# A change to a kernel

A Trainium2 kernel in raw Bass. Each change is traced through the code before it is run; then its result is given, and at the end why.

## The inputs

From the reference program:

~~~python
kernel_name = 'mk_gnn_resnorm_d1_gnn_r64_f66c49'
_drawn_inputs = setup_inputs
def setup_inputs(seed: int=0):
    np.random.seed(seed)
    _w = jnp.asarray
    def _rec_inputs():
        import jax
        import jax.numpy as jnp
        _gk = jax.random.key(seed)
        x = -0.000202 + 1 * jax.random.normal(jax.random.fold_in(_gk, 1), (100000, 128), jnp.float32)
        src = jax.random.randint(jax.random.fold_in(_gk, 2), (25000,), 0, 100000, jnp.int32)
        dst = jax.random.randint(jax.random.fold_in(_gk, 3), (25000,), 0, 100000, jnp.int32)
        _o = jnp.argsort(dst, stable=True)
        src = src[_o]
        dst = dst[_o]
        return (x, src, dst)
    x, src, dst = _rec_inputs()
    def _L0_gnn_setup():
        import jax, jax.numpy as jnp
        import numpy as np
        N_NODES = 50000
        N_EDGES = 12500
        H = 128
        T = 2
        key = jax.random.key(seed)
        ks = jax.random.split(key, 8)
        s = 0.05
        return {'h': jax.random.normal(ks[0], (N_NODES, H), jnp.float32), 'edges': jax.random.randint(ks[1], (N_EDGES, 2), 0, N_NODES, jnp.int64), 'W_msg': jax.random.normal(ks[2], (T, 2 * H, 2 * H), jnp.float32) * s, 'b_msg': jax.random.normal(ks[3], (T, 2 * H), jnp.float32) * s, 'W_ih': jax.random.normal(ks[4], (T, 3 * H, 2 * H), jnp.float32) * s, 'W_hh': jax.random.normal(ks[5], (T, 3 * H, H), jnp.float32) * s, 'b_ih': jax.random.normal(ks[6], (T, 3 * H), jnp.float32) * s, 'b_hh': jax.random.normal(ks[7], (T, 3 * H), jnp.float32) * s}
    _L0_gnn_all = _L0_gnn_setup()
    _L0_gnn_in = {k: v for k, v in _L0_gnn_all.items() if k in ('W_msg', 'b_msg', 'W_ih', 'W_hh', 'b_ih', 'b_hh')}
    del _L0_gnn_all
    return {'x': x, 'src': src, 'dst': dst, 'L0_gnn_W_msg': _L0_gnn_in['W_msg'], 'L0_gnn_b_msg': _L0_gnn_in['b_msg'], 'L0_gnn_W_ih': _L0_gnn_in['W_ih'], 'L0_gnn_W_hh': _L0_gnn_in['W_hh'], 'L0_gnn_b_ih': _L0_gnn_in['b_ih'], 'L0_gnn_b_hh': _L0_gnn_in['b_hh']}
def setup_inputs(seed=0):
    import zlib
    import numpy as np
    out = dict(_drawn_inputs(seed))
    spreads = {}
    factors = {'L0_gnn_b_msg': 6.613, 'L0_gnn_b_ih': 5.745, 'L0_gnn_b_hh': 8.0}
    for name, (base, spread) in spreads.items():
        noise = np.random.default_rng([zlib.crc32(name.encode()), seed]).standard_normal(out[name].shape)
        drawn = base * np.exp(spread * noise) if base else spread * noise
        out[name] = jnp.asarray(drawn.astype(out[name].dtype))
    for name, factor in factors.items():
        out[name] = (out[name] * factor).astype(out[name].dtype)
    return out
~~~

## The kernel

This version passes the check below. Parts that the changes do not touch are left out, as marked.

~~~python
from contextlib import ExitStack
import concourse.bass as bass
from concourse import mybir
P = 128
TILES = 4
SLOTS = P * TILES
# ... lines 7 to 13 stand in the diff
F32 = mybir.dt.float32
BF16 = mybir.dt.bfloat16
I32 = mybir.dt.int32
ALU = mybir.AluOpType
ACT = mybir.ActivationFunctionType
def build(nc, x, src, dst, W_msg, b_msg, W_ih, W_hh, b_ih, b_hh, out):
    N, H = x.shape
    E = src.shape[0]
    assert H == P and W_msg.shape[0] == 2
# ... lines 23 to 40 stand in the diff
        def sb(name, shape, dt=F32):
            return ctx.enter_context(nc.sbuf_tensor(name, shape, dt))
        def sem(name):
            return ctx.enter_context(nc.semaphore(name))
# ... lines 45 to 48 left out
        h_table = nc.dram_tensor("h_table", [N, P], F32, kind="Internal").ap()
        xd_spill = nc.dram_tensor("xd_spill", [NB, P, SLOTS], F32, kind="Internal").ap()
        rows_d = nc.dram_tensor("rows_d", [3, EP], BF16, kind="Internal").ap()
        deg_d = nc.dram_tensor("deg_d", [1, EP], F32, kind="Internal").ap()
# ... lines 53 to 58 stand in the diff
        hT = [sb(f"hT{k}", [P, SLOTS]) for k in range(2)]
        rz = [sb(f"rz{k}", [P, 2, 2 * P]) for k in range(2)]
# ... lines 61 to 67 left out
        stage = [sb(f"stage{k}", [P, 2 * TILES], I32) for k in range(RING)]
        stage_out = [sb(f"stage_out{k}", [P, TILES], I32) for k in range(WIDE)]
        WA = [sb(f"WA{t}", [P, 3 * P]) for t in range(2)]
        WD = [sb(f"WD{t}", [P, 3 * P]) for t in range(2)]
        WH = [sb(f"WH{t}", [P, 3 * P]) for t in range(2)]
        WB = [sb(f"WB{t}", [96, GATES], BF16) for t in range(2)]
        ident = sb("ident", [P, P])
        sel = sb("sel", [P, 3])
        eps_col = sb("eps_col", [P, 1])
        st = [sb(f"st{k}", [P, LN_ROWS, 6]) for k in range(2)]
        small = [sb(f"small{k}", [P, 8, LN_ROWS]) for k in range(2)]
        pad_idx = sb("pad_idx", [1, 2 * P], I32)
        psS = [ctx.enter_context(nc.psum_tensor(f"psS{k}", [P, SLOTS], F32)) for k in range(2)]
        psD = [ctx.enter_context(nc.psum_tensor(f"psD{k}", [P, SLOTS], F32)) for k in range(2)]
        psG = [ctx.enter_context(nc.psum_tensor(f"psG{k}", [P, 2, GATES], F32)) for k in range(2)]
# ... lines 83 to 86 left out
        def over_h1(cols, dt=F32):
# ... lines 88 to 129 left out
        staged = sem("staged")
# ... lines 131 to 133 left out
        carry_in = sem("carry_in")
        deg_ready = sem("deg_ready")
# ... lines 136 to 143 stand in the diff
                self.turned = sem(f"turned_{p}")
                self.scan_a = sem(f"scan_a_{p}")
# ... lines 146 to 150 left out
                self.npre_done = sem(f"npre_done_{p}")
                self.tanh_done = sem(f"tanh_done_{p}")
# ... lines 153 to 166 stand in the diff
        sct_staged = sem("sct_staged")
        scattered = sems("scattered", RING)
        staged2 = sem("staged2")
        xd_in = sems("xd_in", RING)
# ... lines 171 to 179 left out
        final_out = sems("final_out", WIDE)
        block = ctx.enter_context(nc.Block())
        def known(b):
# ... lines 183 to 204 stand in the diff
        def cols(b):
            return bass.ds(b * SLOTS, SLOTS)
# ... lines 207 to 210 left out
        def ln_p(s):
            return LN_TAIL_P if known(s) and s == LN_FULL else P
        @block.sync
        def _(sp):
# ... lines 215 to 250 left out
            def rows_load(R, b, u):
                k = u % RING
                if at_least(b, RING):
                    sp.wait_ge(R.gated, 2 * (b - RING) + 2)
                sp.dma_start(same[k][:, :], rows_d[0:1, cols(b)].broadcast_to([P, SLOTS]))\
                  .then_inc(R.rows_in[k], 16)
                for r in (1, 2):
                    sp.dma_start(degl[k][32 * (r - 1):32 * (r - 1) + 3, :],
# ... lines 259 to 271 stand in the diff
                sp.dma_start(lnbuf[k][0:ln_p(s)], ln_rows(x, s)).then_inc(ln_in[k], 16)
# ... lines 273 to 308 stand in the diff
                if at_least(b, RING):
                    sp.wait_ge(y_done, 2 * (b - RING) + 2)
                sp.dma_start(lnbuf[2][:, k * TILES:(k + 1) * TILES, :],
                             xd_spill[bass.ds(b, 1)].rearrange("a p (t f) -> (a p) t f", t=TILES))\
                  .then_inc(xd_in[k], 16)
# ... lines 314 to 321 stand in the diff
            nc.gpsimd.memset(pad_idx[:, P:2 * P], 0).then_inc(pad_set, 1)
# ... lines 323 to 326 left out
            nc.gpsimd.memset(eps_col[:, :], EPS).then_inc(consts, 1)
            def gather(buf, table, idx, k, done):
                for t in range(TILES):
                    nc.gpsimd.indirect_dma_start(
                        out=buf[:, t * P:(t + 1) * P], out_offset=None, in_=table,
                        in_offset=bass.IndirectOffsetOnAxis(ap=idx[:, k * TILES + t:k * TILES + t + 1], axis=0),
                    ).then_inc(done, 16)
            def scatter(table, buf, idx, t0, done):
                for t in range(TILES):
                    nc.gpsimd.indirect_dma_start(
                        out=table, out_offset=bass.IndirectOffsetOnAxis(ap=idx[:, t:t + 1], axis=0),
# ... lines 338 to 365 stand in the diff
                    wait_apart(pool, R2.turned, b - RING + 1)
                gather(srcbuf[u % RING], h_table, stage[u % RING], 0, R2.src_in[u % RING])
            def scatter_2(b, u):
                wait_apart(pool, out_staged, b + 1)
# ... lines 370 to 382 stand in the diff
                pool.wait_ge(final_out[u], (BODIES + (u == 0)) * 16 * TILES)
        @block.tensor
        def _(pe):
            pe.wait_ge(consts, 2)
            pe.wait_ge(idx_f, 1)
            for k, f in enumerate((f_idx[2], f_node, f_out)):
                for c in range(2):
                    last = nc.tensor.transpose(psG[k % 2][:, k // 2, c * P:(c + 1) * P], f[:, c * P:(c + 1) * P],
                                               ident[:, :])
            last.then_inc(idx_t, 1)
            pe.wait_ge(ends_ready, 1)
            pe.wait_ge(idx_ready, 1)
            for k, f in enumerate((f_local, f_head)):
                for c in range(2):
                    last = nc.tensor.matmul(psS[0][0:1, (2 * k + c) * P:(2 * k + c + 1) * P],
                                            f[:, c * P + P - 1:c * P + P], ident[:, :], start=True, stop=True)
            last.then_inc(ends_row, 1)
# ... lines 400 to 403 left out
            last.then_inc(carry_in, 1)
# ... lines 405 to 414 left out
            last.then_inc(w_t, 1)
            pe.wait_ge(w_tc, 1)
            pe.wait_ge(bm_ready, 1)
            for t in range(2):
# ... lines 419 to 424 left out
                for c in range(2):
                    last = nc.tensor.matmul(psG[t][0:96, 1, 0:3 * P], bm_rep[t][:, c, :], wihT[t][:, c, :],
                                            start=(c == 0), stop=(c == 1))
            last.then_inc(w_c, 1)
# ... lines 429 to 436 stand in the diff
                    nc.tensor.transpose(psS[v][:, t * P:(t + 1) * P], srcbuf[k][:, t * P:(t + 1) * P], ident[:, :])
                for t in range(TILES):
                    last = nc.tensor.transpose(psD[v][:, t * P:(t + 1) * P], dstbuf[k][:, t * P:(t + 1) * P],
                                               ident[:, :])
                last.then_inc(R.turned, 1)
            def gates(R, w, b, u, i):
# ... lines 443 to 449 stand in the diff
                        pe.wait_ge(R.npre_done, q - 1)
                    for t in range(2):
                        c = slice((2 * g + t) * P, (2 * g + t + 1) * P)
                        G = psG[g][:, t, :]
# ... lines 454 to 456 left out
                        last = nc.tensor.matmul(G[:, P:4 * P], hT[v][:, c], WH[w][:, :], start=False, stop=True)
                    last.then_inc(R.gated, 1)
# ... lines 459 to 469 stand in the diff
            for t in range(2):
                nc.scalar.activation(wihT[t][:, 0, :], psS[t][:, 0:3 * P], ACT.Copy)
                nc.scalar.activation(wihT[t][:, 1, :], psD[t][:, 0:3 * P], ACT.Copy)
                last = nc.scalar.activation(WH[t][:, :], psG[t][:, 0, 0:3 * P], ACT.Copy)
            last.then_inc(w_tc, 1)
            def evac(R, b, u):
                act.wait_ge(R.turned, b + 1)
                if at_least(b, 2):
                    act.wait_ge(R.gated, 2 * (b - 1))
                nc.scalar.activation(hT[u % 2][:, :], psD[u % 2][:, :], ACT.Copy).then_inc(R.hT_ready, 1)
            def sigmoids(R, b, g):
                q = 2 * b + g
                act.wait_ge(R.gated, q + 1)
                if at_least(b, 1):
                    act.wait_ge(R.updated, q - 1)
                nc.scalar.activation(rz[g][:, :, :], psG[g][:, :, P:3 * P], ACT.Sigmoid).then_inc(R.rz_ready, 1)
# ... lines 486 to 545 stand in the diff
                nc.scalar.activation(dstbuf[u % RING][:, :], h1[:, cols(b)], ACT.Copy)\
                  .then_inc(R2.dst_in[u % RING], 1)
            def f_sqrt(b, v):
                act.wait_ge(f_w, b + 1)
                nc.scalar.activation(small[v][:, 4, 0:TILES], small[v][:, 3, 0:TILES], ACT.Sqrt,
                                     bias=eps_col[:, :], scale=0.25).then_inc(f_sd, 1)
            def f_apply(b, u):
                act.wait_ge(f_coef, b + 1)
                y, v = y_rows(u), u % 2
                for t in range(TILES):
                    last = nc.scalar.activation(y[:, t, :], y[:, t, :], ACT.Identity,
# ... lines 557 to 563 stand in the diff
            def step_2(b, u, i):
                if at_least(b, 1):
# ... lines 566 to 572 left out
                if not known(b) or b + RING - 2 <= LAST and b >= 1:
                    load_h(b + RING - 2, u + RING - 2)
# ... lines 575 to 582 stand in the diff
            f_apply(LAST, 0)
        @block.vector
        def _(dve):
# ... lines 586 to 593 left out
            last = nc.vector.memset(ones_f, 1.0)
# ... lines 595 to 614 left out
            nc.vector.scalar_tensor_tensor(out=f_out, in0=f_same, scalar=SKIP, in1=f_node,
                                           op0=ALU.mult, op1=ALU.add).then_inc(idx_f, 1)
# ... lines 617 to 621 left out
            def stage_idx(b, u, ready, scat=False):
                d, a = (stage_out, slice(2, 3)) if scat else (stage, slice(0, 2))
                nc.vector.tensor_copy(d[u][:, :].rearrange("p (b k t) -> p b k t", b=1, t=TILES),
                                      idx_all[:, bass.ds(b, 1), a, :]).then_inc(ready, 1)
# ... lines 626 to 637 left out
            nc.vector.tensor_tensor_scan(carry[0:1, 1:2 * P + 1], ends[0:1, 2 * P:4 * P], ends[0:1, 0:2 * P], 0.0,
                                         ALU.mult, ALU.add).then_inc(carry_row, 1)
# ... lines 640 to 648 left out
            nc.vector.tensor_tensor(b_lo, f_deg, b_hi, ALU.subtract).then_inc(deg_ready, 1)
# ... lines 650 to 653 left out
            last.then_inc(bm_ready, 1)
# ... lines 655 to 657 left out
            for t in range(2):
# ... lines 659 to 677 left out
                last = nc.vector.scalar_tensor_tensor(out=WB[t][:, :], in0=part[t][2][0:96, :],
                                                      scalar=sel[0:96, 2:3], in1=pick[t][1][0:96, :],
                                                      op0=ALU.mult, op1=ALU.add)
# ... lines 681 to 687 stand in the diff
                if at_least(b, 1):
                    dve.wait_ge(R.scan_a, b)
                nc.vector.tensor_tensor_scan(aT[v][:, :], same[u % RING][:, :], psS[v][:, :],
                                             aT[1 - v][:, SLOTS - 1:SLOTS], ALU.mult, ALU.add).then_inc(R.scan_a, 1)
            def scan_dst(R, b, u):
                v = u % 2
                dve.wait_ge(R.hT_ready, b + 1)
                if R is R1:
                    if at_least(b, 1):
                        dve.wait_ge(R.scanned, b)
                    nc.vector.tensor_tensor_scan(dhT[v][:, :], same[u % RING][:, :], psD[v][:, :],
                                                 dhT[1 - v][:, SLOTS - 1:SLOTS], ALU.mult, ALU.add)\
                      .then_inc(R.scanned, 1)
                else:
                    nc.vector.tensor_tensor(dhT[v][:, :], deg_rep[u % RING], psD[v][:, :], ALU.mult)\
                      .then_inc(R.scanned, 1)
            def candidate(R, b, g):
                dve.wait_ge(R.rz_ready, 2 * b + g + 1)
                nc.vector.tensor_tensor(npre[g][:, :, :], rz[g][:, :, 0:P], psG[g][:, :, 3 * P:4 * P],
                                        ALU.mult).then_inc(R.rh_done, 1)
# ... lines 708 to 724 stand in the diff
                return h1[:, bass.ds(b * SLOTS + g * 2 * P, 2 * P)].rearrange("p (t f) -> p t f", t=2)
            def moments(v, n, rows, bn, total, w):
                S, T = small[v], st[v]
                dve.wait_ge(bn[0], bn[1])
                nc.vector.tensor_tensor(S[0:n, 0, 0:rows], T[0:n, 0:rows, 1], T[0:n, 0:rows, 4], ALU.add)
                nc.vector.tensor_tensor(S[0:n, 1, 0:rows], T[0:n, 0:rows, 1], T[0:n, 0:rows, 4], ALU.subtract)
                nc.vector.tensor_tensor(S[0:n, 2, 0:rows], T[0:n, 0:rows, 2], T[0:n, 0:rows, 5], ALU.add)\
                  .then_inc(total[0], 1)
                dve.wait_ge(total[0], 2 * total[1] - 1)
                nc.vector.tensor_tensor(S[0:n, 1, 0:rows], S[0:n, 1, 0:rows], S[0:n, 1, 0:rows], ALU.mult)\
                  .then_inc(total[0], 1)
# ... lines 736 to 816 stand in the diff
            for k in range(2):
# ... lines 818 to 829 stand in the diff
                nc.vector.tensor_tensor(y[:, 2 * g:2 * g + 2, :], hout[g][:, :, :],
                                        lnbuf[2][:, TILES * k + 2 * g:TILES * k + 2 * g + 2, :], ALU.add)\
                  .then_inc(y_done, 1)
            def y_stats(b, u, g):
                dve.wait_ge(y_done, 2 * b + g + 1)
                for t in (2 * g, 2 * g + 1):
                    last = nc.vector.bn_stats(st[u % 2][:, t, :], y_rows(u)[:, t, :])
                if g == 1:
                    last.then_inc(f_bn, 1)
# ... lines 839 to 841 left out
            def finish(b, v):
                S = small[v]
                dve.wait_ge(f_sd, b + 1)
                nc.vector.reciprocal(S[:, 5, 0:TILES], S[:, 4, 0:TILES]).then_inc(f_rs, 1)
                dve.wait_ge(f_rs, b + 1)
                nc.vector.scalar_tensor_tensor(out=S[:, 7, 0:TILES], in0=S[:, 0, 0:TILES], scalar=-0.5,
                                               in1=S[:, 5, 0:TILES], op0=ALU.mult, op1=ALU.mult).then_inc(f_coef, 1)
# ... lines 849 to 855 stand in the diff
                stage_idx(b, u, out_staged, scat=True)
                if more:
# ... lines 858 to 869 left out
                if at_least(b, 1):
                    finish(b - 1, (u - 1) % 2)
# ... lines 872 to 879 stand in the diff
            finish(LAST, 0)
# ... lines 881 to 896 left out
~~~

## The check

Each version is built for the chip and then run in the instruction-level simulator with its race detector on. The run must end, and the outputs must be finite and agree with the reference within bounds. A version can fail by a data race, a semaphore race, a deadlock, NaN or inf, wrong values, a read of memory that it has not written, or a refusal by the build. The simulator fills memory that was never written with NaN and refuses most reads of bytes that still belong to an earlier tile.

## Change 1, to the kernel above

~~~diff
--- before.py
+++ after.py
@@ -7,7 +7,7 @@
 RING = 4
 WIDE = 8
 LAG = 4
-APPLY_LAG = 7
+SCT_LAG = 2
 LN_ROWS = 16
 SKIP = float(1 << 20)
 EPS = 1e-5
@@ -23,18 +23,26 @@
     NB = -(-E // SLOTS)
     NT = NB * TILES
     EP = NB * SLOTS
-    BODIES = (NB - 1) // WIDE
-    assert NB == BODIES * WIDE + 1 and BODIES >= 4
     LAST = NB - 1
+    BODIES1 = LAST // RING
+    BODIES = LAST // WIDE
+    assert NB == BODIES1 * RING + 1 == BODIES * WIDE + 1
+    HALF = BODIES1 // 2
+    FIRST_B = HALF * RING
+    assert HALF >= 2 and BODIES1 - HALF >= 3 and SCT_LAG <= RING
     LN_FULL = N // (P * LN_ROWS)
     LN_TAIL_P = (N - LN_FULL * P * LN_ROWS) // LN_ROWS
     assert LN_TAIL_P * LN_ROWS + LN_FULL * P * LN_ROWS == N and 0 < LN_TAIL_P < P
-    LN_1A = 4 * BODIES
-    LN_BODIES = (LN_FULL - LN_1A) // 4
-    assert LN_1A + 4 * LN_BODIES == LN_FULL and LN_BODIES == BODIES
-    COPY = -(-N // (NB * 16)) * 16
-    COPY_LAST = N - COPY * LAST
-    assert 0 < COPY_LAST <= COPY
+    assert LN_FULL == 2 * (LAST - FIRST_B) == LAST
+    CHUNKS = 2 * FIRST_B
+    COPY = N // (CHUNKS * 16) * 16
+    COPY_REST = N - COPY * CHUNKS
+    assert 0 < COPY_REST < COPY and COPY_REST % 16 == 0
+    LN_STEPS = 14
+    assert LN_STEPS < LN_ROWS
+    GUESS = float(0x5f3759df - (1 << 30) - (1 << 22))
+    STAGED_IN_LOOP = 2 * (LAST - 2 - FIRST_B) + 1
+    assert STAGED_IN_LOOP == LAST - 3
     GATES = 4 * P
     ctx = ExitStack()
     with ctx:
@@ -53,6 +61,7 @@
         h1 = sb("h1", [P, EP])
         srcbuf = [sb(f"srcbuf{k}", [P, SLOTS]) for k in range(RING)]
         dstbuf = [sb(f"dstbuf{k}", [P, SLOTS]) for k in range(RING)]
+        sctbuf = [sb(f"sctbuf{k}", [P, SLOTS]) for k in range(RING)]
         lnbuf = [sb(f"lnbuf{k}", [P, LN_ROWS, P]) for k in range(4)]
         aT = [sb(f"aT{k}", [P, SLOTS]) for k in range(2)]
         dhT = [sb(f"dhT{k}", [P, SLOTS]) for k in range(2)]
@@ -136,8 +145,10 @@
         deg_out = sem("deg_out")
         spilled = sems("spilled", RING)
         copied = sems("copied", 2)
+        rest_copied = sem("rest_copied")
         class Round:
-            def __init__(self, p):
+            def __init__(self, p, wide):
+                self.wide = wide
                 self.src_in = sems(f"src_in_{p}_", RING)
                 self.dst_in = sems(f"dst_in_{p}_", RING)
                 self.rows_in = sems(f"rows_in_{p}_", RING)
@@ -153,14 +164,11 @@
                 self.diff_done = sem(f"diff_done_{p}")
                 self.zd_done = sem(f"zd_done_{p}")
                 self.updated = sem(f"updated_{p}")
-        R1, R2 = Round("1"), Round("2")
+        R1, R2 = Round("1", RING), Round("2", WIDE)
         ln_in = sems("ln_in", 4)
         ln_out = sems("ln_out", 4)
         ln_bn = sem("ln_bn")
-        ln_sum = sem("ln_sum")
-        ln_w = sem("ln_w")
-        ln_sd = sem("ln_sd")
-        ln_rs = sem("ln_rs")
+        ln_chain = sem("ln_chain")
         ln_coef = sem("ln_coef")
         ln_done = sem("ln_done")
         h1_staged = sem("h1_staged")
@@ -183,22 +191,27 @@
             return isinstance(b, int)
         def at_least(b, n):
             return not known(b) or b >= n
-        def bodies(eng, step):
-            for u in range(WIDE):
-                step(u, u, 0)
-            with eng.Fori(1, BODIES - 1) as i:
-                for u in range(WIDE):
-                    step(i * WIDE + u, u, i)
-            for u in range(WIDE):
-                step((BODIES - 1) * WIDE + u, u, BODIES - 1)
-        def ln_bodies(eng, step):
-            for k in range(4):
-                step(LN_1A + k, k, BODIES)
-            with eng.Fori(1, LN_BODIES) as j:
-                for k in range(4):
-                    step(j * 4 + LN_1A + k, k, j + BODIES)
-        def uses(u, i):
-            return i * (WIDE // RING) + u // RING
+        def body(step, wide, i):
+            for u in range(wide):
+                step(i * wide + u, u, i)
+        def bodies(eng, step, wide, first, n, peel_last=True):
+            body(step, wide, first)
+            with eng.Fori(first + 1, first + n - (1 if peel_last else 0)) as i:
+                body(step, wide, i)
+            if peel_last:
+                body(step, wide, first + n - 1)
+        def round_1(eng, step_a, step_b):
+            bodies(eng, step_a, RING, 0, HALF, False)
+            bodies(eng, step_b, RING, HALF, BODIES1 - HALF)
+            step_b(LAST, 0, BODIES1)
+        def round_2(eng, step):
+            bodies(eng, step, WIDE, 0, BODIES)
+            step(LAST, 0, BODIES)
+        def uses(R, u, i):
+            return i * (R.wide // RING) + u // RING
+        def stream(b, u, i, g):
+            q = (b - FIRST_B) * 2 + g
+            return q, (2 * u + g) % 4, (i - HALF) * 2 + u // 2
         def wait_apart(eng, semaphore, value):
             eng.wait_ge(semaphore, value)
             eng.sem_inc(sp_steps if eng.engine == mybir.EngineType.SP else pool_steps, 1)
@@ -259,13 +272,13 @@
                                  rows_d[r:r + 1, cols(b)].broadcast_to([3, SLOTS])).then_inc(R.rows_in[k], 16)
                 if R is R2:
                     sp.dma_start(deg_rep[k], deg_d[:, cols(b)].broadcast_to([P, SLOTS])).then_inc(R.rows_in[k], 16)
-            def copy_chunk(b, u):
-                if at_least(b, 2):
-                    wait_apart(sp, copied[u % 2], (b - (u % 2)) * 8)
-                n = COPY_LAST if known(b) and b == LAST else COPY
-                sp.dma_start(h_table[bass.ds(b * COPY, n), :].rearrange("(a r) f -> a (r f)", a=16),
-                             x[bass.ds(b * COPY, n), :].rearrange("(a r) f -> a (r f)", a=16))\
-                  .then_inc(copied[u % 2], 16)
+            def copy_chunks(b):
+                for g in range(2):
+                    if at_least(b, 1):
+                        wait_apart(sp, copied[g], b * 16)
+                    sp.dma_start(h_table[bass.ds((b * 2 + g) * COPY, COPY), :].rearrange("(a r) f -> a (r f)", a=16),
+                                 x[bass.ds((b * 2 + g) * COPY, COPY), :].rearrange("(a r) f -> a (r f)", a=16))\
+                      .then_inc(copied[g], 16)
             def ln_load(s, k, before):
                 if not known(before) or before > 0:
                     wait_apart(sp, ln_out[k], before * 16)
@@ -273,36 +286,36 @@
             def ln_store(s, k):
                 sp.wait_ge(ln_done, s + 1)
                 sp.dma_start(ln_rows(out, s), lnbuf[k][0:ln_p(s)]).then_inc(ln_out[k], 16)
-            def step(b, u, i):
+            def spill(b, u, i):
+                sp.wait_ge(R1.dst_in[u % RING], (uses(R1, u, i) + 1) * 16 * TILES)
+                sp.dma_start(xd_spill[bass.ds(b, 1)].rearrange("a p f -> (a p) f"),
+                             dstbuf[u % RING][:, :]).then_inc(spilled[u % RING], 16)
+            def step_a(b, u, i):
+                rows_load(R1, b + 2, u + 2)
+                spill(b, u, i)
+                copy_chunks(b)
+            def step_b(b, u, i):
                 if not known(b) or b + 2 <= LAST:
                     rows_load(R1, b + 2, u + 2)
-                copy_chunk(b, u)
-                if u % 2 == 1 and (not known(b) or b // 2 + 1 < LN_1A):
-                    ln_load(4 * i + u // 2 + 1, (u // 2 + 1) % 4, i + (u == WIDE - 1))
-                if u % 2 == 0 and at_least(b, 6):
-                    ln_store(4 * i + u // 2 - 3, (u // 2 + 1) % 4)
-                sp.wait_ge(R1.dst_in[u % RING], (uses(u, i) + 1) * 16 * TILES)
-                sp.dma_start(xd_spill[bass.ds(b, 1)].rearrange("a p f -> (a p) f"),
-                             dstbuf[u % RING][:, :]).then_inc(spilled[u % RING], 16)
+                spill(b, u, i)
+                for g in range(2):
+                    q, k, before = stream(b, u, i, g)
+                    if at_least(b, FIRST_B + 1):
+                        ln_store(q - 2, (k + 2) % 4)
+                    if not known(q) or q + 2 <= LN_FULL:
+                        ln_load(q + 2, (k + 2) % 4, before + (k >= 2))
             rows_load(R1, 0, 0)
             rows_load(R1, 1, 1)
+            sp.dma_start(h_table[CHUNKS * COPY:N, :].rearrange("(a r) f -> a (r f)", a=16),
+                         x[CHUNKS * COPY:N, :].rearrange("(a r) f -> a (r f)", a=16)).then_inc(rest_copied, 16)
             ln_load(0, 0, 0)
-            bodies(sp, step)
-            step(LAST, 0, BODIES)
-            for g in range(LN_1A - 2, LN_1A):
-                ln_store(g, g % 4)
-            def step_b(s, k, before):
-                ln_load(s, k, before)
-                if at_least(s, LN_1A + 2):
-                    ln_store(s - 2, (k + 2) % 4)
-            ln_bodies(sp, step_b)
-            step_b(LN_FULL, 0, BODIES + LN_BODIES)
-            ln_store(LN_FULL - 1, 3)
+            ln_load(1, 1, 0)
+            round_1(sp, step_a, step_b)
             ln_store(LN_FULL, 0)
             for u in range(RING):
-                sp.wait_ge(spilled[u], (uses(0, BODIES) + (u == 0)) * 16)
+                sp.wait_ge(spilled[u], (BODIES1 + (u == 0)) * 16)
             for k in range(4):
-                sp.wait_ge(ln_out[k], (BODIES + LN_BODIES + (k == 0)) * 16)
+                sp.wait_ge(ln_out[k], (LN_FULL // 4 + (k == 0)) * 16)
             sp.wait_ge(R1.updated, 2 * NB)
             def xd_load(b, u):
                 k = u % RING
@@ -314,8 +327,7 @@
             def step_2(b, u, i):
                 rows_load(R2, b, u)
                 xd_load(b, u)
-            bodies(sp, step_2)
-            step_2(LAST, 0, BODIES)
+            round_2(sp, step_2)
         @block.gpsimd
         def _(pool):
             nc.gpsimd.memset(pad_idx[:, 0:P], -1).then_inc(pad_set, 1)
@@ -338,28 +350,41 @@
                         in_=buf[:, (t0 + t) * P:(t0 + t + 1) * P], in_offset=None,
                         bounds_check=N - 1, oob_is_err=False,
                     ).then_inc(done, 16)
-            def step(b, u, i):
-                k = u % RING
+            def gather_src(b, u):
                 wait_apart(pool, staged, b + 1)
                 if at_least(b, RING):
                     wait_apart(pool, R1.turned, b - RING + 1)
-                gather(srcbuf[k], x, stage[k], 0, R1.src_in[k])
+                gather(srcbuf[u % RING], x, stage[u % RING], 0, R1.src_in[u % RING])
+            def gather_dst(b, u, i):
+                k = u % RING
                 if at_least(b, RING):
                     wait_apart(pool, R1.updated, 2 * (b - RING) + 2)
-                    wait_apart(pool, spilled[k], uses(u, i) * 16)
+                    wait_apart(pool, spilled[k], uses(R1, u, i) * 16)
                 gather(dstbuf[k], x, stage[k], 1, R1.dst_in[k])
-            bodies(pool, step)
-            step(LAST, 0, BODIES)
-            pool.wait_ge(copied[0], (LAST // 2 + 1) * 16)
-            pool.wait_ge(copied[1], (LAST // 2) * 16)
+            def scatter_1(q, k):
+                wait_apart(pool, sct_staged, q + 1)
+                wait_apart(pool, h1_staged, q + 1)
+                scatter(h_table, sctbuf[k], stage_out[k], 0, scattered[k])
+            def step_a(b, u, i):
+                gather_src(b, u)
+                gather_dst(b, u, i)
             def step_b(b, u, i):
-                wait_apart(pool, sct_staged, b + 1)
-                wait_apart(pool, h1_staged, b + 1)
-                scatter(h_table, srcbuf[u % RING], stage_out[u % RING], 0, scattered[u % RING])
-            bodies(pool, step_b)
-            step_b(LAST, 0, BODIES)
-            for u in range(RING):
-                pool.wait_ge(scattered[u], (uses(0, BODIES) + (u == 0)) * 16 * TILES)
+                if known(b) and b == FIRST_B + SCT_LAG:
+                    for g in range(2):
+                        pool.wait_ge(copied[g], FIRST_B * 16)
+                    pool.wait_ge(rest_copied, 16)
+                gather_src(b, u)
+                q, k, _ = stream(b, u, i, 0)
+                if at_least(b, FIRST_B + SCT_LAG):
+                    scatter_1(q - 2 * SCT_LAG, (k - 2 * SCT_LAG) % 4)
+                gather_dst(b, u, i)
+                if at_least(b, FIRST_B + SCT_LAG):
+                    scatter_1(q + 1 - 2 * SCT_LAG, (k + 1 - 2 * SCT_LAG) % 4)
+            round_1(pool, step_a, step_b)
+            for j in range(2 * (LAST - FIRST_B - SCT_LAG) + 2, NB):
+                scatter_1(j, j % 4)
+            for k in range(4):
+                pool.wait_ge(scattered[k], (LAST // 4 + (k == 0)) * 16 * TILES)
             def gather_2(b, u):
                 wait_apart(pool, staged2, b + 1)
                 if at_least(b, RING):
@@ -370,13 +395,12 @@
                 wait_apart(pool, f_done, b + 1)
                 scatter(out, y_rows(u).rearrange("p r f -> p (r f)"), stage_out[u], 0, final_out[u])
             for k in range(4):
-                pool.wait_ge(ln_out[k], (BODIES + LN_BODIES + (k == 0)) * 16)
+                pool.wait_ge(ln_out[k], (LN_FULL // 4 + (k == 0)) * 16)
             def step_2(b, u, i):
                 gather_2(b, u)
                 if at_least(b, LAG):
                     scatter_2(b - LAG, (u - LAG) % WIDE)
-            bodies(pool, step_2)
-            step_2(LAST, 0, BODIES)
+            round_2(pool, step_2)
             for b in range(LAST - LAG + 1, LAST + 1):
                 scatter_2(b, b % WIDE)
             for u in range(WIDE):
@@ -429,8 +453,8 @@
             pe.wait_ge(w_ready, 1)
             def turn(R, b, u, i, dst_n):
                 k, v = u % RING, u % 2
-                pe.wait_ge(R.src_in[k], (uses(u, i) + 1) * 16 * TILES)
-                pe.wait_ge(R.dst_in[k], (uses(u, i) + 1) * dst_n)
+                pe.wait_ge(R.src_in[k], (uses(R, u, i) + 1) * 16 * TILES)
+                pe.wait_ge(R.dst_in[k], (uses(R, u, i) + 1) * dst_n)
                 if at_least(b, 2):
                     pe.wait_ge(R.scanned, b - 1)
                 for t in range(TILES):
@@ -443,7 +467,7 @@
                 v = u % 2
                 pe.wait_ge(R.scanned, b + 1)
                 pe.wait_ge(R.hT_ready, b + 1)
-                pe.wait_ge(R.rows_in[u % RING], (uses(u, i) + 1) * (48 if R is R1 else 64))
+                pe.wait_ge(R.rows_in[u % RING], (uses(R, u, i) + 1) * (48 if R is R1 else 64))
                 for g in range(2):
                     q = 2 * b + g
                     if at_least(b, 1):
@@ -459,11 +483,11 @@
             for R, w, dst_n in ((R1, 0, 16 * TILES), (R2, 1, 1)):
                 def step(b, u, i):
                     if not known(b) or b < LAST:
-                        turn(R, b + 1, (u + 1) % WIDE, i + (u == WIDE - 1), dst_n)
+                        turn(R, b + 1, (u + 1) % R.wide, i + (u == R.wide - 1), dst_n)
                     gates(R, w, b, u, i)
                 turn(R, 0, 0, 0, dst_n)
-                bodies(pe, step)
-                step(LAST, 0, BODIES)
+                bodies(pe, step, R.wide, 0, LAST // R.wide)
+                step(LAST, 0, LAST // R.wide)
         @block.scalar
         def _(act):
             act.wait_ge(w_t, 1)
@@ -486,60 +510,45 @@
             def tanhs(R, b, g):
                 act.wait_ge(R.npre_done, 2 * b + g + 1)
                 nc.scalar.activation(nn[g][:, :, :], npre[g][:, :, :], ACT.Tanh).then_inc(R.tanh_done, 1)
-            def ln_sqrt(s, v):
-                act.wait_ge(ln_w, s + 1)
-                nc.scalar.activation(small[v][0:ln_p(s), 4, :], small[v][0:ln_p(s), 3, :], ACT.Sqrt,
-                                     bias=eps_col[0:ln_p(s), :]).then_inc(ln_sd, 1)
-            def ln_apply(s, k, piece=None):
+            def ln_apply(s, k, rows):
                 act.wait_ge(ln_coef, s + 1)
                 n, v = ln_p(s), k % 2
-                rows = range(LN_ROWS) if piece is None else range(4 * piece, 4 * piece + 4)
                 for r in rows:
                     last = nc.scalar.activation(lnbuf[k][0:n, r, :], lnbuf[k][0:n, r, :], ACT.Identity,
                                                 bias=small[v][0:n, 7, r:r + 1], scale=small[v][0:n, 6, r:r + 1])
-                if piece in (None, 3):
+                if rows[-1] == LN_ROWS - 1:
                     last.then_inc(ln_done, 1)
-            def step(b, u, i):
+            def stage_h1(q, k, before):
+                act.wait_ge(R1.updated, 2 * q + 2)
+                if at_least(q, 4):
+                    act.wait_ge(scattered[k], before * 16 * TILES)
+                nc.scalar.activation(sctbuf[k][:, :], h1[:, cols(q)], ACT.Copy).then_inc(h1_staged, 1)
+            def step_a(b, u, i):
+                if at_least(b, 1):
+                    tanhs(R1, b - 1, 1)
+                evac(R1, b + 1, u + 1)
+                sigmoids(R1, b, 0)
+                tanhs(R1, b, 0)
+                sigmoids(R1, b, 1)
+            def step_b(b, u, i):
                 for g in range(2):
-                    w = 2 * u + g
+                    q, k, before = stream(b, u, i, g)
                     if g == 1:
                         tanhs(R1, b, 0)
-                    elif at_least(b, 1):
+                    else:
                         tanhs(R1, b - 1, 1)
-                    if g == 0 and (not known(b) or b < LAST):
-                        evac(R1, b + 1, u + 1)
-                    if at_least(b, 2) and w % 4 == 0:
-                        ln_sqrt(4 * i + w // 4 - 1, (w // 4 - 1) % 2)
-                    if at_least(b, 3) and not (known(b) and 2 * b + g < APPLY_LAG):
-                        a = w - APPLY_LAG
-                        ln_apply(4 * i + a // 4, (a // 4) % 4, a % 4)
+                        if not known(b) or b < LAST:
+                            evac(R1, b + 1, u + 1)
+                    if not known(q) or q <= STAGED_IN_LOOP:
+                        stage_h1(q, k, before)
                     sigmoids(R1, b, g)
+                    if at_least(q, 1):
+                        ln_apply(q - 1, (k - 1) % 4, range(LN_ROWS))
             evac(R1, 0, 0)
-            bodies(act, step)
-            step(LAST, 0, BODIES)
+            round_1(act, step_a, step_b)
             tanhs(R1, LAST, 1)
-            for a in range(2 * NB - APPLY_LAG, 4 * LN_1A):
-                ln_apply(a // 4, (a // 4) % 4, a % 4)
-            def stage_h1(b, u, i):
-                k = u % RING
-                act.wait_ge(R1.updated, 2 * b + 2)
-                if at_least(b, RING):
-                    act.wait_ge(scattered[k], uses(u, i) * 16 * TILES)
-                else:
-                    act.wait_ge(R1.turned, NB)
-                nc.scalar.activation(srcbuf[k][:, :], h1[:, cols(b)], ACT.Copy).then_inc(h1_staged, 1)
-            def step_b(s, k, before):
-                j = before - BODIES
-                for u in (2 * k, 2 * k + 1):
-                    stage_h1(j * WIDE + u, u, j)
-                ln_sqrt(s, k % 2)
-                if at_least(s, LN_1A + 1):
-                    ln_apply(s - 1, (k - 1) % 4)
-            ln_bodies(act, step_b)
-            stage_h1(LAST, 0, BODIES)
-            ln_sqrt(LN_FULL, 0)
-            ln_apply(LN_FULL - 1, 3)
-            ln_apply(LN_FULL, 0)
+            for j in range(STAGED_IN_LOOP + 1, NB):
+                stage_h1(j, j % 4, j // 4)
             def load_h(b, u):
                 if at_least(b, RING):
                     act.wait_ge(R2.updated, 2 * (b - RING) + 2)
@@ -557,7 +566,7 @@
                                                 bias=small[v][:, 7, t:t + 1], scale=small[v][:, 5, t:t + 1])
                 last.then_inc(f_done, 1)
             for u in range(RING):
-                act.wait_ge(spilled[u], (uses(0, BODIES) + (u == 0)) * 16)
+                act.wait_ge(spilled[u], (BODIES1 + (u == 0)) * 16)
             for u in range(RING - 1):
                 load_h(u, u)
             evac(R2, 0, 0)
@@ -575,8 +584,7 @@
                 if at_least(b, 1):
                     f_sqrt(b - 1, (u - 1) % 2)
                 sigmoids(R2, b, 1)
-            bodies(act, step_2)
-            step_2(LAST, 0, BODIES)
+            round_2(act, step_2)
             tanhs(R2, LAST, 1)
             f_apply(LAST - 1, (LAST - 1) % WIDE)
             f_sqrt(LAST, 0)
@@ -681,7 +689,7 @@
             last.then_inc(w_ready, 1)
             def scan_src(R, b, u, i):
                 v = u % 2
-                dve.wait_ge(R.rows_in[u % RING], (uses(u, i) + 1) * (48 if R is R1 else 64))
+                dve.wait_ge(R.rows_in[u % RING], (uses(R, u, i) + 1) * (48 if R is R1 else 64))
                 dve.wait_ge(R.turned, b + 1)
                 if at_least(b, 2):
                     dve.wait_ge(R.gated, 2 * (b - 1))
@@ -708,17 +716,15 @@
                 dve.wait_ge(R.rh_done, 2 * b + g + 1)
                 nc.vector.tensor_tensor(npre[g][:, :, :], npre[g][:, :, :], psG[g][:, :, 0:P],
                                         ALU.add).then_inc(R.npre_done, 1)
-            def update(R, b, u, g, to, between=(None, None)):
+            def update(R, b, u, g, to, between=None):
                 h = dstbuf[u % RING][:, g * 2 * P:(g + 1) * 2 * P].rearrange("p (t f) -> p t f", t=2)
                 dve.wait_ge(R.tanh_done, 2 * b + g + 1)
                 nc.vector.tensor_tensor(dd[g][:, :, :], h, nn[g][:, :, :], ALU.subtract).then_inc(R.diff_done, 1)
-                if between[0]:
-                    between[0]()
+                if between:
+                    between()
                 dve.wait_ge(R.diff_done, 2 * b + g + 1)
                 nc.vector.tensor_tensor(dd[g][:, :, :], rz[g][:, :, P:2 * P], dd[g][:, :, :], ALU.mult)\
                   .then_inc(R.zd_done, 1)
-                if between[1]:
-                    between[1]()
                 dve.wait_ge(R.zd_done, 2 * b + g + 1)
                 nc.vector.tensor_tensor(to, nn[g][:, :, :], dd[g][:, :, :], ALU.add).then_inc(R.updated, 1)
             def h1_group(b, g):
@@ -736,81 +742,96 @@
                 dve.wait_ge(total[0], 2 * total[1])
                 nc.vector.scalar_tensor_tensor(out=S[0:n, 3, 0:rows], in0=S[0:n, 2, 0:rows], scalar=4.0 / P,
                                                in1=S[0:n, 1, 0:rows], op0=ALU.mult, op1=ALU.add).then_inc(w, 1)
-            def ln_stats(s, k, rows):
-                n, v = ln_p(s), k % 2
+            def ln_chain_step(s, k, c):
+                n, S, T = ln_p(s), small[k % 2], st[k % 2]
+                row = [S[0:n, j, :] for j in range(8)]
+                if c == 0:
+                    dve.wait_ge(ln_bn, s + 1)
+                    if at_least(s, 2):
+                        dve.wait_ge(ln_done, s - 1)
+                    nc.vector.tensor_tensor(row[0], T[0:n, :, 1], T[0:n, :, 4], ALU.add)
+                    nc.vector.tensor_tensor(row[1], T[0:n, :, 1], T[0:n, :, 4], ALU.subtract)
+                    last = nc.vector.tensor_tensor(row[2], T[0:n, :, 2], T[0:n, :, 5], ALU.add)
+                else:
+                    dve.wait_ge(ln_chain, s * LN_STEPS + c)
+                    if c == 1:
+                        nc.vector.scalar_tensor_tensor(out=row[1], in0=row[1], scalar=-0.5, in1=row[1],
+                                                       op0=ALU.mult, op1=ALU.mult)
+                        last = nc.vector.tensor_scalar(row[2], row[2], -2.0 / P, -EPS / 2, ALU.mult, ALU.add)
+                    elif c == 2:
+                        last = nc.vector.tensor_tensor(row[3], row[1], row[2], ALU.add)
+                    elif c == 3:
+                        last = nc.vector.tensor_scalar(row[4].bitcast(I32), row[3].bitcast(I32), -0.5, GUESS,
+                                                       ALU.mult, ALU.add)
+                    elif c == LN_STEPS - 1:
+                        nc.vector.tensor_scalar(row[6], row[4], 2.0, None, ALU.mult)
+                        last = nc.vector.scalar_tensor_tensor(out=row[7], in0=row[0], scalar=-1.0, in1=row[4],
+                                                              op0=ALU.mult, op1=ALU.mult)
+                    elif (c - 4) % 3 == 0:
+                        last = nc.vector.tensor_tensor(row[1], row[4], row[4], ALU.mult)
+                    elif (c - 4) % 3 == 1:
+                        last = nc.vector.tensor_tensor(row[1], row[1], row[3], ALU.mult)
+                    else:
+                        last = nc.vector.scalar_tensor_tensor(out=row[4], in0=row[1], scalar=1.5, in1=row[4],
+                                                              op0=ALU.add, op1=ALU.mult)
+                last.then_inc(ln_coef if c == LN_STEPS - 1 else ln_chain, 1)
+                if c == LN_STEPS - 1:
+                    dve.sem_inc(ln_chain, 1)
+            def ln_stats(s, k, before, rows):
+                n = ln_p(s)
+                if rows[0] == 0:
+                    dve.wait_ge(ln_in[k], before * 16 + 16)
                 for r in rows:
-                    last = nc.vector.bn_stats(st[v][0:n, r, :], lnbuf[k][0:n, r, :])
-                if rows[-1] == LN_ROWS - 1:
-                    last.then_inc(ln_bn, 1)
-            def ln_begin(s, k, before):
-                dve.wait_ge(ln_in[k], before * 16 + 16)
-            def ln_moments(s, k):
-                if at_least(s, 2):
-                    dve.wait_ge(ln_done, s - 1)
-                moments(k % 2, ln_p(s), LN_ROWS, (ln_bn, s + 1), (ln_sum, s + 1), ln_w)
-            def ln_finish(s, v):
-                n, S = ln_p(s), small[v]
-                dve.wait_ge(ln_sd, s + 1)
-                nc.vector.reciprocal(S[0:n, 5, :], S[0:n, 4, :]).then_inc(ln_rs, 1)
-                dve.wait_ge(ln_rs, s + 1)
-                nc.vector.tensor_scalar(S[0:n, 6, :], S[0:n, 5, :], 2.0, None, ALU.mult)
-                nc.vector.scalar_tensor_tensor(out=S[0:n, 7, :], in0=S[0:n, 0, :], scalar=-1.0, in1=S[0:n, 5, :],
-                                               op0=ALU.mult, op1=ALU.mult).then_inc(ln_coef, 1)
-            def step(b, u, i):
+                    last = nc.vector.bn_stats(st[k % 2][0:n, r, :], lnbuf[k][0:n, r, :])
+                    if r == LN_ROWS - 1:
+                        last.then_inc(ln_bn, 1)
+                    if at_least(s, 1) and r < LN_STEPS:
+                        ln_chain_step(s - 1, (k - 1) % 4, r)
+            def next_indices(b, u, i):
+                dve.wait_ge(R1.src_in[u % RING], (uses(R1, u, i) + 1) * 16 * TILES)
+                dve.wait_ge(R1.dst_in[u % RING], (uses(R1, u, i) + 1) * 16 * TILES)
+                stage_idx(b + RING, u % RING, staged)
+            def sct_indices(q, k, before):
+                if at_least(q, 4):
+                    dve.wait_ge(scattered[k], before * 16 * TILES)
+                stage_idx(q, k, sct_staged, scat=True)
+            def step_a(b, u, i):
+                next_indices(b, u, i)
+                scan_src(R1, b + 1, (u + 1) % RING, i + (u == RING - 1))
+                if at_least(b, 1):
+                    update(R1, b - 1, u - 1, 1, h1_group(b - 1, 1))
+                candidate(R1, b, 0)
+                scan_dst(R1, b + 1, u + 1)
+                update(R1, b, u, 0, h1_group(b, 0))
+                candidate(R1, b, 1)
+            def step_b(b, u, i):
+                more = not known(b) or b < LAST
                 if not known(b) or b + RING <= LAST:
-                    dve.wait_ge(R1.src_in[u % RING], (uses(u, i) + 1) * 16 * TILES)
-                    dve.wait_ge(R1.dst_in[u % RING], (uses(u, i) + 1) * 16 * TILES)
-                    stage_idx(b + RING, u % RING, staged)
+                    next_indices(b, u, i)
                 for g in range(2):
-                    w = 2 * u + g
-                    more = not known(b) or b < LAST
-                    if g == 0 and more:
-                        scan_src(R1, b + 1, u + 1 if u + 1 < WIDE else 0, i + (u + 1 == WIDE))
-                    if g == 1 and more:
+                    q, k, before = stream(b, u, i, g)
+                    if not known(q) or q <= STAGED_IN_LOOP:
+                        sct_indices(q, k, before)
+                    streams = not known(q) or q <= LN_FULL
+                    if streams:
+                        ln_stats(q, k, before, range(LN_STEPS))
+                    if more and g == 0:
+                        scan_src(R1, b + 1, (u + 1) % RING, i + (u == RING - 1))
+                    if more and g == 1:
                         scan_dst(R1, b + 1, u + 1)
-                    s, k, r = 4 * i + w // 4, (w // 4) % 4, 4 * (w % 4)
-                    if more and w % 4 == 0:
-                        ln_begin(s, k, i)
-                    fill = (lambda: ln_stats(s, k, range(r, r + 2)), lambda: ln_stats(s, k, range(r + 2, r + 4)))
-                    fill = fill if more else (None, None)
-                    if g == 1:
-                        update(R1, b, u, 0, h1_group(b, 0), fill)
-                    elif at_least(b, 1):
-                        update(R1, b - 1, u - 1, 1, h1_group(b - 1, 1), fill)
+                    tail = (lambda: ln_stats(q, k, before, range(LN_STEPS, LN_ROWS))) if streams else None
+                    if g == 0:
+                        update(R1, b - 1, u - 1, 1, h1_group(b - 1, 1), tail)
                     else:
-                        fill[0]()
-                        fill[1]()
-                    if more and w % 4 == 3:
-                        ln_moments(s, k)
-                    if w % 4 == 1 and at_least(b, 2):
-                        ln_finish(4 * i + w // 4 - 1, (w // 4 - 1) % 2)
+                        update(R1, b, u, 0, h1_group(b, 0), tail)
                     candidate(R1, b, g)
             dve.wait_ge(w_ready, 1)
             scan_src(R1, 0, 0, 0)
             scan_dst(R1, 0, 0)
-            bodies(dve, step)
-            step(LAST, 0, BODIES)
+            round_1(dve, step_a, step_b)
             update(R1, LAST, 0, 1, h1_group(LAST, 1))
-            def stage_sct(b, u, i):
-                if at_least(b, RING):
-                    dve.wait_ge(scattered[u % RING], uses(u, i) * 16 * TILES)
-                stage_idx(b, u % RING, sct_staged, scat=True)
-            def step_b(s, k, before):
-                j = before - BODIES
-                for u in (2 * k, 2 * k + 1):
-                    stage_sct(j * WIDE + u, u, j)
-                ln_begin(s, k, before)
-                ln_stats(s, k, range(LN_ROWS))
-                ln_moments(s, k)
-                if at_least(s, LN_1A + 1):
-                    ln_finish(s - 1, (k - 1) % 2)
-            ln_bodies(dve, step_b)
-            stage_sct(LAST, 0, BODIES)
-            ln_begin(LN_FULL, 0, BODIES + LN_BODIES)
-            ln_stats(LN_FULL, 0, range(LN_ROWS))
-            ln_moments(LN_FULL, 0)
-            ln_finish(LN_FULL - 1, 1)
-            ln_finish(LN_FULL, 0)
+            for j in range(STAGED_IN_LOOP + 1, NB):
+                sct_indices(j, j % 4, j // 4)
             for u in range(RING):
                 stage_idx(u, u, staged2)
             dve.wait_ge(R1.scanned, NB)
@@ -818,12 +839,12 @@
                 last = nc.vector.memset(aT[k][:, SLOTS - 1:SLOTS], 0.0)
             link(last)
             for u in range(RING):
-                dve.wait_ge(scattered[u], (uses(0, BODIES) + (u == 0)) * 16 * TILES)
+                dve.wait_ge(scattered[u], (LAST // 4 + (u == 0)) * 16 * TILES)
             dve.wait_ge(ln_done, LN_FULL + 1)
             def residual(b, u, i, g):
                 y, k = y_rows(u), u % RING
                 if g == 0:
-                    dve.wait_ge(xd_in[k], uses(u, i) * 16 + 16)
+                    dve.wait_ge(xd_in[k], uses(R2, u, i) * 16 + 16)
                     if not known(i) or i > 0:
                         dve.wait_ge(final_out[u], i * 16 * TILES)
                 dve.wait_ge(R2.updated, 2 * b + g + 1)
@@ -849,7 +870,7 @@
             def step_2(b, u, i):
                 more = not known(b) or b < LAST
                 if not known(b) or b + RING <= LAST:
-                    dve.wait_ge(R2.src_in[u % RING], (uses(u, i) + 1) * 16 * TILES)
+                    dve.wait_ge(R2.src_in[u % RING], (uses(R2, u, i) + 1) * 16 * TILES)
                     stage_idx(b + RING, u % RING, staged2)
                 if not known(i) or i > 0:
                     dve.wait_ge(final_out[u], i * 16 * TILES)
@@ -872,8 +893,7 @@
                 candidate(R2, b, 1)
             scan_src(R2, 0, 0, 0)
             scan_dst(R2, 0, 0)
-            bodies(dve, step_2)
-            step_2(LAST, 0, BODIES)
+            round_2(dve, step_2)
             update(R2, LAST, 0, 1, hout[1][:, :, :])
             residual(LAST, 0, BODIES, 1)
             y_stats(LAST, 0, 1)
~~~

### Trace

1. Hunks in order.
 - Constants: `APPLY_LAG` becomes `SCT_LAG = 2`; new `BODIES1`, `FIRST_B`, `CHUNKS`, `COPY_REST`, `LN_STEPS`, `GUESS`, `STAGED_IN_LOOP`.
 - SBUF: `sctbuf`, four [128, 512] F32.
 - Semaphores: `rest_copied`; `ln_sum/ln_w/ln_sd/ln_rs` fold into `ln_chain`; beside them `Round` gets `wide`, the loop width.
 - Loops: `body`, `round_1`, `round_2`, `uses(R, u, i)`, `stream`.
 - SP: table copy moves into the first half of round 1, LN loads and stores into the second half.
 - Pool: round-1 scatters run inside the second half, from `sctbuf`.
 - PE: loop width per round.
 - ACT: `ln_sqrt` removed, whole-tile `ln_apply`, `stage_h1` into `sctbuf`.
 - DVE: `ln_chain_step` (Newton inverse square root), interleaved with `bn_stats`; tail code after round 1 replaced.

2. Constants. E = 25000, so NB = 49, LAST = 48, BODIES1 = 12, BODIES = 6, HALF = 6, FIRST_B = 24. LN_FULL = 100000 // 2048 = 48, tail partitions (100000 - 98304)/16 = 106. `LN_FULL == 2 * (LAST - FIRST_B) == LAST` gives 48 = 48 = 48. COPY = 100000 // 768 * 16 = 2080, COPY_REST = 160, a multiple of 16. STAGED_IN_LOOP = 2*22 + 1 = 45 = LAST - 3. Every assert holds.

3. SBUF. `sctbuf` adds 8 KiB per partition. `h1` is 98 KiB, `lnbuf` 32 KiB, and `srcbuf`, `dstbuf` and `sctbuf` total 24 KiB. Lines 61 to 67 are left out, so the total cannot be formed; nothing printed shows an overflow.

4. `stream`. For b = 4i + u, q = 8(i-6) + 2u + g, k = q % 4, and `before` = 2(i-6) + u//2 = q // 4. At b = 24: q = 0, 1. At b = 36 (i = 9, u = 0): q = 24, k = 0, before = 6. At LAST (i = 12, u = 0): q = 48 and 49, k = 0 and 1, before = 12. The slot counts agree.

5. Copy against scatter. Could a scatter into `h_table` precede the copy? SP issues chunks for b = 0..23, 24 per semaphore; Pool at b = 26 waits `copied[g]` for 24 * 16 and `rest_copied` for 16. The Trainium skill's page on DMA says that the full multiple of 16 means the data has landed. Each reuse of `copied[g]` waits for the previous total `b * 16`, so two increments in flight do not mix. Closed.

6. `sctbuf` and `stage_out` reuse. `stage_h1(q)` waits `scattered[k] >= before * 64`; `sct_indices` does the same. Does this tie a cycle? Scatter q-4 sits in Pool's trip b = 24 + q/2. For q = 4 that is b = 26: Pool first needs `staged` 27 (DVE trip 22) and `turned` 23, then `sct_staged` 1 and `h1_staged` 1, both from trip 24. `gather_dst(26)` feeds `turn(26)`, which PE does in trip 25, and ACT and DVE meet the b = 26 scatter waits later. No cycle. The last in-loop scatters at LAST are 44 and 45; 46 to 48 follow in the tail loop, with matching staging loops. Closed.

7. LN buffers. At q, SP stores tile q-2 and loads q+2 into the same slot after `ln_out[k]` reaches (q+2)//4 * 16. At b = 48: q = 48 stores 46 and skips load 50; q = 49 stores 47; then `ln_store(LN_FULL, 0)` waits `ln_done >= 49`. The final `ln_out` counts are 13, 12, 12, 12, which match.

8. Chain arithmetic. row3 = -(4var + eps)/2. Its int32 bits are -2^31 + bits(v) - 2^23; times -0.5 gives 2^30 - bits(v)/2 + 2^22, and adding `GUESS` leaves the usual magic number minus bits(v)/2. The fp32 conversion loses only low bits, which the page on VectorE warns of ("exact only below 2^24"); it is only a seed. Steps 4 to 12 are three Newton iterations. Numerically sound.

9. Chain counts. Each tile adds 13 engine increments to `ln_chain`, then `dve.sem_inc(ln_chain, 1)`, making 14. Step c waits s*14 + c, the exact total of everything issued before it, so no other mix meets it. Each dependent step has a wait, as the page on VectorE requires of a same-engine read after a write. `small[k % 2]` of tile s-2 is protected by `ln_done >= s - 1`. Closed.

10. Does every tile get its chain? `ln_chain_step` is called only here: `if at_least(s, 1) and r < LN_STEPS: ln_chain_step(s - 1, (k - 1) % 4, r)`, inside `ln_stats(s, ...)`. So the statistics of tile s carry the chain of tile s-1. Trip b = 24, q = 0: no chain. q = 1: chain 0, steps 0..13. A middle trip, q = 24: chain 23. Trip LAST, g = 0, q = 48: `streams` holds, `ln_stats(48)` runs chain 47. Trip LAST, g = 1, q = 49: `streams = not known(q) or q <= LN_FULL` is false, because q is the integer 49; no `ln_stats`. Chain 48 would have to come after the loop.

11. The code after `round_1(dve, step_a, step_b)` is `update(R1, LAST, 0, 1, ...)`, then `sct_indices` for j = 46..48, then `stage_idx(u, u, staged2)`, then `dve.wait_ge(R1.scanned, NB)`. No chain step for tile 48 is there. The old tail had `ln_finish(LN_FULL, 0)`, which was removed. The hunk is contiguous up to line 837 and the next printed line is the `for k in range(2)` of the memsets, so no left-out line hides a call.

12. Counting `ln_coef`: it rises by one at c = 13 of chains 0..47, so it stops at 48. ACT at LAST, g = 1: q = 49, `if at_least(q, 1): ln_apply(q - 1, ...)` calls `ln_apply(48, 0, range(16))`, whose first line is `act.wait_ge(ln_coef, s + 1)`, that is 49. That value never comes.

13. Consequences. ACT stops before `tanhs(R1, LAST, 1)`, so `R1.tanh_done` stays at 97. DVE's `update(R1, LAST, 0, 1, ...)` waits for 98 and stops. SP waits at `ln_store(48)` for `ln_done` 49. Pool waits in its tail at `scatter_1(46)` for `sct_staged` 47, which DVE never gives. PE waits in round 2. All five stand still, whatever the schedule.

14. Remaining places. `gather_2` into `srcbuf` would be ordered through all `scattered` counts, `h1_staged` and `R1.updated` 98. The `tail` lambda is called within its own iteration, so its late binding of q, k, `before` is harmless. ACT writes `lnbuf` in place only after `ln_coef`, hence after `bn_stats`. No race met earlier appears.

15. Ranking. The missing chain for tile 48 is certain on every schedule and met near the end of round 1; nothing found before it fails. The forecast is a hang, with ACT waiting for `ln_coef` 49 while the count stays at 48.

Verdict before the run: it deadlocks (chance of passing: 3 in 100).

### Result

The version deadlocked.

~~~text
DeadlockException: Deadlock detected!
simulate(): machine quiescent with 29 timeline(s) still parked — deadlock:
  core 0 I-2334: parked on SemWait { wait: SyncWait { sync_type: semaphore, id: 191, ant_name: Some("sct_staged"), wait_mode: sem_ge_imm, wait_value: Some(47), wait_reg: None }, receive_overhead_ns: 8 }
  core 0 I-3739: parked on SemWait { wait: SyncWait { sync_type: semaphore, id: 154, ant_name: Some("src_in_2_0"), wait_mode: sem_ge_imm, wait_value: Some(64), wait_reg: None }, receive_overhead_ns: 12 }
  core 0 I-5598: parked on SemWait { wait: SyncWait { sync_type: semaphore, id: 188, ant_name: Some("ln_coef"), wait_mode: sem_ge_imm, wait_value: Some(49), wait_reg: None }, receive_overhead_ns: 8 }
[cut]
~~~

## Trying a fix

Steps 10 to 13 of the trace found this fault. `ln_coef` 49 is ACT's wait in `ln_apply(48)`, `sct_staged` 47 is Pool's in `scatter_1(46)`, and `src_in_2_0` 64 is PE's in round 2's first `turn`. The message is cut after these.

~~~diff
--- before.py
+++ after.py
@@ -830,4 +830,6 @@
             scan_dst(R1, 0, 0)
             round_1(dve, step_a, step_b)
+            for c in range(LN_STEPS):
+                ln_chain_step(LN_FULL, 0, c)
             update(R1, LAST, 0, 1, h1_group(LAST, 1))
             for j in range(STAGED_IN_LOOP + 1, NB):
~~~

Chain 48 raises `ln_coef` to 49 before DVE's last `update`, whose `tanh_done` 98 comes only after ACT's `ln_apply(48)`; placed after it, both would still hang. Its own waits are met: `ln_bn` 49, `ln_done` 47 from `ln_apply(46)`, `ln_chain` from 673 to 685. It needs no new space. The risk is a fault in round 2 or in the numerics that the hang hid; the printed waits there look complete. Chance of passing: 88 in 100.

The patched version passed the check.

The pass confirms that the missing chain for tile 48 was the fault, and that round 2 and the numerics, which the hang had kept from being checked, hold in the simulator; the patched version was not run on a chip. The patch cures the fault and keeps the whole change. Only tile 48's chain has no `bn_stats` between its steps. The printed staging and scatter tails already reach their last items, so no other place needs mending.

## Why change 1 failed

The deciding rule comes from the code: `act.wait_ge(ln_coef, s + 1)` passes for a tile only after its chain's last step, and `ln_chain_step` was called only with the next tile's statistics. The last tile has no next one. Before the change, `ln_finish(LN_FULL, 0)` in DVE's tail gave that last increment. A chip would likely hang as well (not run): the Trainium skill's page on debugging hangs lists unsatisfiable semaphore waits as a cause.

The trace in hindsight. The forecast of a deadlock was right. Steps 10 to 12 decided it, and step 13's reading of ACT, Pool and PE agrees with the message. The message as printed does not show the DVE and SP waits of step 13. The trace named no second fault, and the patched version's pass showed none.

To carry over. When a finishing stage is moved into the next item's loop body, count its last item: check that some call still runs it and that the increments reach the count of the consumer's final wait.
